# A change to a kernel

A Trainium2 kernel in raw Bass. Each change is traced through the code before it is run; then its result is given, and at the end why.

## The inputs

The reference program's inputs, by name, type and shape:

~~~text
x: float32 [32, 112, 256]
ctx_768: float32 [32, 375, 192]
L0_xattn_Wq: float32 [256, 1024]
L0_xattn_Wkv: float32 [192, 2048]
L0_xattn_Wproj: float32 [1024, 256]
L0_xattn_bproj: float32 [256]
L0_ffn_gate_w: float32 [256, 8]
L0_ffn_gate_up_w: float32 [8, 256, 1024]
L0_ffn_down_w: float32 [8, 512, 256]
~~~

## The kernel

This version passes the check below. Parts that the changes do not touch are left out, as marked.

~~~python
from contextlib import ExitStack
import numpy as np
import concourse.bass as bass
from concourse import mybir
from concourse.alu_op_type import AluOpType as ALU
F32 = mybir.dt.float32
F32R = mybir.dt.float32r
BF16 = mybir.dt.bfloat16
I32 = mybir.dt.int32
U32 = mybir.dt.uint32
ACT = mybir.ActivationFunctionType
AX = mybir.AxisListType
B, LQ, C = 32, 112, 256
LKV, CTX = 375, 192
H, DK = 16, 64
HD = H * DK
P = 128
NP = B // 2
KT, KR = 3, LKV // 3
# ... lines 20 to 25 stand in the diff
G = 4
E, FF = 8, 512
TOK = B * LQ
CAP = TOK // P * P
assert CAP == TOK
STRIDE = CAP + P
NT = (2 * TOK + E * (P - 1)) // P
assert NT % 4 == 3
# ... lines 34 to 58 stand in the diff
    return sum(it[2] != "V" for it in items)
class Ahead:
    def __init__(self, i):
        self.items = START if i is None else LAST if isinstance(i, int) and i == NP - 1 else PAIR
# ... lines 63 to 65 left out
        self.n0 = base * len(START) + k * len(PAIR)
        self.split0 = base * n_split(START) + k * n_split(PAIR)
        self.v0 = base * (len(START) - n_split(START)) + k * (len(PAIR) - n_split(PAIR))
        self.bank0 = base * len(START) % 2
    def at(self, odd, step):
        return [k for k, it in enumerate(self.items) if it[0] == odd and it[1] == step]
    def find(self, odd, kind, a):
        return [k for k, it in enumerate(self.items) if (it[0], it[2], it[3]) == (odd, kind, a)][0]
    def bank(self, k):
        return (self.bank0 + k) % 2
    def made(self, k):
        return self.n0 + k + 1
    def split(self, k):
        return self.split0 + n_split(self.items[:k + 1])
    def values(self, k):
        return self.v0 + k + 1 - n_split(self.items[:k + 1])
    def split_in_pair_before(self, odd, kind, a):
        k = [n for n, it in enumerate(PAIR) if (it[0], it[2], it[3]) == (odd, kind, a)][0]
        return self.split0 - n_split(PAIR[k + 1:])
# ... lines 85 to 87 left out
def known(v):
    return isinstance(v, int)
def there(v, end):
    return not known(v) or 0 <= v < end
# ... lines 92 to 107 left out
def attention_and_experts(nc, x, ctx_in, Wq, Wkv, Wproj, bproj, gate_w, gate_up_w, down_w, out):
# ... lines 109 to 111 left out
    with ExitStack() as stack:
# ... lines 113 to 116 left out
        def sb(name, shape, dt):
            bytes_ = int(np.prod(shape[1:])) * (2 if dt == BF16 else 4)
            t = nc.alloc_sbuf_tensor_at(name, shape, dt, offset=place["at"])
            place["at"] += (bytes_ + 31) // 32 * 32
            assert place["at"] <= base + size, name
            return t
        def sem(name):
            return stack.enter_context(nc.semaphore(name))
        ident = sb("ident", [P, P], F32)
        before = sb("before", [LQ, LQ], BF16)
# ... lines 127 to 143 left out
        WqL = sb("WqL", [P, 2, HD], F32R)
        WkvH = sb("WkvH", [P, 2 * HD], F32R)
        WkvL = sb("WkvL", [P, 2 * HD], F32R)
        WkvT = sb("WkvT", [P, 2 * HD], F32R)
        WkvU = sb("WkvU", [P, 2 * HD], F32R)
        y_sb = sb("y_sb", [KR, 2, KT, 2 * P], F32)
        yA_h = sb("yA_h", [P, 2, LKE], F32R)
        yA_l = sb("yA_l", [P, 2, LKE], F32R)
        yB = sb("yB", [P, 2, LKE], F32R)
        K_h = sb("K_h", [P, NJ, LKE], F32R)
        K_l = sb("K_l", [P, NJ, LKE], F32R)
# ... lines 155 to 161 stand in the diff
        WpH = sb("WpH", [P, NJ, C], F32R)
        WpL = sb("WpL", [P, NJ, C], F32R)
        gw = sb("gw", [P, 2, E], F32)
        bias = sb("bias", [LQ, C], F32)
# ... lines 166 to 172 stand in the diff
        xT_h = sb("xT_h", [P, 2, 2 * LQ], F32R)
        xT_l = sb("xT_l", [P, 2, 2 * LQ], F32R)
# ... lines 175 to 187 left out
        neg_top = sb("neg_top", [LQ, 1], F32)
# ... lines 189 to 232 left out
        banks = [stack.enter_context(nc.psum_tensor(f"bank{k}", [P, 512], F32)) for k in range(8)]
        S_ps, PT_ps, A_ps, O_ps, C_ps = banks[0:2], banks[2:4], banks[4:6], banks[6], banks[7]
# ... lines 235 to 239 left out
        passed = sem("passed")
# ... lines 241 to 245 left out
        made = sem("made")
        hi_done, lo_done = sem("hi_done"), sem("lo_done")
# ... lines 248 to 257 stand in the diff
        st2, ag2, eps2, rs2, hn_done = sem("st2"), sem("ag2"), sem("eps2"), sem("rs2"), sem("hn_done")
        hnT_made, hnT_done = sem("hnT_made"), sem("hnT_done")
        logits_made, top_neg, gates_done = sem("logits_made"), sem("top_neg"), sem("gates_done")
# ... lines 261 to 288 left out
        def load_expert(eng, e):
            eng.dma_start(Wgu[:, e, 1].bitcast(F32), gate_up_w[e].rearrange("(k p) n -> p k n", p=P)).then_inc(wgu_raw[e], 16)
# ... lines 291 to 403 left out
        def _(pool):
# ... lines 405 to 433 left out
            def norm_x(pair):
                pool.wait_ge(ag1, 2 * pair + 2)
                pool.sem_inc(passed, 1)
                pool.tensor_scalar(std1[:, :, 0], mv1[:, :, 1], EPS, None, ALU.add).then_inc(eps1, 1)
                pool.wait_ge(eps1, pair + 1)
# ... lines 439 to 445 stand in the diff
                    pool.tensor_scalar(xn[:, r, :], x_sb[:, r, :], mv1[:, r, 0:1], std1[:, r, 1:2],
                                       ALU.subtract, ALU.mult).then_inc(xn_done, 1)
            norm_x(0)
# ... lines 449 to 452 left out
            pool.tensor_tensor(wp_lo, raw[:, 1, :], wp_hi.bitcast(F32), ALU.subtract).then_inc(wp_done, 1)
            def scatter(b, slot):
# ... lines 455 to 457 left out
                pool.sem_inc(passed, 1)
# ... lines 459 to 461 left out
            def lo_of_expert(e):
                pool.tensor_tensor(Wgu[:, e, 1], Wgu[:, e, 1].bitcast(F32), Wgu[:, e, 0].bitcast(F32),
                                   ALU.subtract).then_inc(wgu_lo[0], 1)
            def split_expert(e):
                pool.wait_ge(wgu_raw[e], 16)
# ... lines 467 to 475 stand in the diff
                            pool.wait_ge(small_in, 32)
                        if not known(b) or b >= 2:
                            pool.wait_ge(x2_done, b - 1)
                        pool.tensor_tensor(x_bias[:, odd, :], x_res[:, odd, :], bias[:], ALU.add).then_inc(xb_done, 1)
                    if there(b - 2, B):
                        scatter(b - 2, odd)
                    if there(b - 1, B):
                        pool.wait_ge(ag2, b)
                        pool.sem_inc(passed, 1)
# ... lines 485 to 490 left out
                        pool.sem_inc(passed, 1)
                        for k, signal in enumerate((hn_done, hn_twin)):
                            pool.tensor_scalar(hn[:, 1 - odd, k, 0:C], x2[:, 1 - odd, :], mv2[:, 0:1], std2[:, 1:2],
                                               ALU.subtract, ALU.mult).then_inc(signal, 1)
                    if known(i) and i == NP and not odd:
                        pool.wait_ge(wgu_hi, 4)
# ... lines 497 to 502 stand in the diff
                        pool.iota(pad_rows[:, :, C:C + 1], [[P, E], [1, 1]], base=2 * TOK, channel_multiplier=1,
                                  allow_small_or_imprecise_dtypes=True).then_inc(pads_ready, 1)
                    if known(i) and i == NP - 1 and odd:
# ... lines 506 to 512 left out
            def four_tiles(i):
                for k in range(4):
                    t = 4 * i + k
                    if there(t - 1, NT):
                        pool.wait_ge(y_done, t)
                        pool.wait_ge(dest_done, t)
                        pool.sem_inc(passed, 1)
# ... lines 520 to 524 left out
        def _(act):
# ... lines 526 to 528 left out
            def evacuate(a, k):
# ... lines 530 to 532 left out
                if kind == "V":
                    half, t = arg
# ... lines 535 to 539 left out
                elif kind == "yT":
                    slot = 0 if step < 0 else odd
                    dst = (yA_h if arg == 0 else yB)[:, slot, 0:LKV]
                    nc.scalar.copy(dst, src[:, 0:LKV]).then_inc(hi_done, 1)
# ... lines 544 to 546 left out
            def hi_of_experts(first, end):
                for e in range(first, end):
                    act.wait_ge(wgu_raw[e], 16)
                    nc.scalar.copy(Wgu[:, e, 0], Wgu[:, e, 1].bitcast(F32)).then_inc(wgu_hi, 1)
# ... lines 551 to 555 left out
            evacuate(a, 2)
            evacuate(a, 3)
# ... lines 558 to 605 stand in the diff
            act.wait_ge(x2_out[0], 16 * NP)
            act.wait_ge(x2_out[1], 16 * NP + 16)
            act.wait_ge(scattered[0], 32 * NP)
            act.wait_ge(scattered[1], 32 * NP)
            def hi_of_rows(t, slot):
                act.wait_ge(hT_made, t + 1)
                nc.scalar.copy(hT_h[:, slot].rearrange("p k n -> p (k n)"), hT_ps[:, 0:2 * P]).then_inc(hT_hi, 1)
# ... lines 613 to 637 left out
        def _(dve):
            def norm_x(pair):
                dve.wait_ge(x_in, 16 * (pair + 1))
                if not known(pair) or pair > 0:
                    dve.wait_ge(xn_done, 2 * pair)
                for r in range(2):
                    nc.vector.bn_stats(stat1[:, r, :], x_sb[:, r, :]).then_inc(st1, 1)
                for r in range(2):
                    dve.wait_ge(st1, 2 * pair + 1 + r)
                    dve.sem_inc(passed, 1)
                    nc.vector.bn_aggr(mv1[:, r, :], stat1[:, r, :]).then_inc(ag1, 1)
            def low_part(a, k):
                odd, step, kind, arg = a.items[k]
                if kind == "V":
                    return
                src = A_ps[a.bank(k)]
                dve.wait_ge(hi_done, a.split(k))
                if kind == "K":
                    lo, ps, hi = K_l[:, arg, :], src[:, 0:LKE], K_h[:, arg, :]
                elif kind == "q":
                    lo, ps, hi = q_l[:, arg, :], src[:, 0:2 * LQ], q_h[:, arg, :]
                elif kind == "yT":
                    slot = 0 if step < 0 else odd
                    if arg == 0:
                        lo, ps, hi = yA_l[:, slot, 0:LKV], src[:, 0:LKV], yA_h[:, slot, 0:LKV]
                    else:
                        lo, ps, hi = yB[CT:P, slot, 0:LKV], src[CT:P, 0:LKV], yB[CT:P, slot, 0:LKV]
                else:
                    lo, hi = xT_l[:, :, arg * LQ:arg * LQ + LQ], xT_h[:, :, arg * LQ:arg * LQ + LQ]
                    ps = src[:, 0:2 * LQ].rearrange("p (k q) -> p k q", k=2)
                nc.vector.tensor_tensor(lo, ps, hi.bitcast(F32), ALU.subtract).then_inc(lo_done, 1)
# ... lines 669 to 671 left out
            norm_x(0)
            dve.wait_ge(w_hi, 1)
            nc.vector.tensor_tensor(WkvL[:], raw[:, 0, :], WkvH[:].bitcast(F32), ALU.subtract).then_inc(w_lo, 1)
            dve.wait_ge(w_hi, 2)
            nc.vector.tensor_tensor(WkvU[:], raw[:, 1, :], WkvT[:].bitcast(F32), ALU.subtract).then_inc(w_lo, 1)
            low_part(a, 2)
            low_part(a, 3)
            dve.wait_ge(w_hi, 3)
            nc.vector.scalar_tensor_tensor(WqL[:].rearrange("p k n -> p (k n)"), raw[:, 0, :], SCALE,
                                           WqH[:].rearrange("p k n -> p (k n)").bitcast(F32),
# ... lines 682 to 697 stand in the diff
                if not known(b) or b >= 2:
                    dve.wait_ge(x2_out[slot], 16 * i)
                nc.vector.tensor_tensor(x2[:, slot, :], C_ps[0:LQ, 0:C], x_bias[:, slot, :], ALU.add).then_inc(x2_done, 1)
                dve.wait_ge(x2_done, b + 1)
                nc.vector.bn_stats(stat2[:], x2[:, slot, :]).then_inc(st2, 1)
                dve.wait_ge(st2, b + 1)
                if not known(b) or b >= 1:
                    dve.wait_ge(hn_twin, b)
                dve.sem_inc(passed, 1)
                nc.vector.bn_aggr(mv2[:], stat2[:]).then_inc(ag2, 1)
            def lo_of_experts(first, end):
                for e in range(first, end):
                    dve.wait_ge(wgu_hi, e - 1)
                    nc.vector.tensor_tensor(Wgu[:, e, 1], Wgu[:, e, 1].bitcast(F32), Wgu[:, e, 0].bitcast(F32),
                                            ALU.subtract).then_inc(wgu_lo[1], 1)
            def choose(b):
                dve.wait_ge(gates_done, b + 1)
                dve.sem_inc(passed, 1)
                nc.vector.max(top[:], gates[:]).then_inc(top_done, 1)
                dve.wait_ge(top_done, b + 1)
                dve.sem_inc(passed, 1)
                nc.vector.max_index(top_i[:], top[:], gates[:]).then_inc(topi_done, 1)
            def mark(b, slot):
                dve.wait_ge(topi_done, b + 1)
                nc.vector.tensor_copy(top_f[:], top_i[:, 0:2]).then_inc(topf_done, 1)
                nc.vector.tensor_reduce(top_sum[:], top[:, 0:2], AX.X, ALU.add).then_inc(tsum_done, 1)
                dve.wait_ge(topf_done, b + 1)
                nc.vector.tensor_tensor(onehot[:], iota_e[0:LQ, :].unsqueeze(1).to_broadcast([LQ, 2, E]),
                                        top_f[:].unsqueeze(2).to_broadcast([LQ, 2, E]),
                                        ALU.is_equal).then_inc(onehot_done, 1)
                dve.wait_ge(tsum_done, b + 1)
                nc.vector.reciprocal(inv_top[:], top_sum[:]).then_inc(tinv_done, 1)
                dve.wait_ge(onehot_done, b + 1)
                nc.vector.tensor_tensor(chosen[:], onehot[:, 0, :], onehot[:, 1, :], ALU.add).then_inc(chosen_done, 1)
                dve.wait_ge(tinv_done, b + 1)
                nc.vector.tensor_scalar(hn[:, slot, :, C + 1], top[:, 0:2], inv_top[:, 0:1], None, ALU.mult).then_inc(kept, 1)
                if not known(b) or b >= 1:
                    dve.wait_ge(next_dest, b)
                nc.vector.tensor_copy(hn[:, slot, :, C], dest[:]).then_inc(kept, 1)
                nc.vector.tensor_scalar(dest[:], dest[:], float(LQ), None, ALU.add).then_inc(next_dest, 1)
            def assign(b, slot):
                dve.wait_ge(counts_made, b + 1)
                nc.vector.tensor_tensor(bin_at[:], C_ps[0:LQ, 0:E], running[0:LQ, :], ALU.add).then_inc(binat_done, 1)
                dve.wait_ge(binat_done, b + 1)
                nc.vector.tensor_tensor(running[:], C_ps[:, E:2 * E], running[:], ALU.add).then_inc(running_done, 1)
                nc.vector.tensor_tensor(picked[:], onehot[:], bin_at[:].unsqueeze(1).to_broadcast([LQ, 2, E]),
                                        ALU.mult).then_inc(picked_done, 1)
                dve.wait_ge(picked_done, b + 1)
                nc.vector.tensor_reduce(rank2[:], picked[:], AX.X, ALU.add).then_inc(rank_done, 1)
# ... lines 747 to 808 stand in the diff
            def step(ins):
                done[0] += 1
# ... lines 811 to 813 left out
            step(nc.vector.tensor_tensor(pad_row[:], iota_p[:], running[:], ALU.add))
            step(nc.vector.tensor_tensor(t_cmp[:], running[:].unsqueeze(2).to_broadcast([P, E, CAP // P]),
                                         iota_tile[:].unsqueeze(1).to_broadcast([P, E, CAP // P]), ALU.is_gt))
            step(nc.vector.tensor_reduce(n_tiles[:], t_cmp[:], AX.X, ALU.add))
            step(nc.vector.tensor_tensor(t_ee[:], n_tiles[:].unsqueeze(1).to_broadcast([P, E, E]), le_mask[:], ALU.mult))
# ... lines 819 to 866 left out
        def _(pe):
            mm = nc.tensor.matmul
            def split_product(dst, pairs):
                todo = [(w, m) for wh, wl, mh, ml in pairs for w, m in ((wh, mh), (wh, ml), (wl, mh))]
                for n, (w, m) in enumerate(todo):
                    last = mm(dst, w, m, start=n == 0, stop=n == len(todo) - 1)
                return last
            def make(a, k, pair):
                odd, step, kind, arg = a.items[k]
                dst = A_ps[a.bank(k)]
                if not a.first or k >= 2:
                    if k >= 2:
                        if a.items[k - 2][2] == "V":
# ... lines 880 to 887 stand in the diff
                    pe.wait_ge(y_in[slot], 32 * (1 if a.first else pair + 2))
                    for t in range(KT):
                        last = nc.tensor.transpose(dst[:, t * KR:t * KR + KR], y_sb[:, slot, t, arg * P:arg * P + P],
                                                   ident[0:KR, 0:KR])
                elif kind == "xT":
                    pe.wait_ge(xn_done, 2 * (0 if a.first else pair + 1) + arg + 1)
                    for t in range(2):
                        last = nc.tensor.transpose(dst[:, t * LQ:t * LQ + LQ], xn[:, arg, t * P:t * P + P],
                                                   ident[0:LQ, 0:LQ])
                elif kind == "K":
                    if arg == 0:
                        pe.wait_ge(lo_done, context_split(a, odd))
                    c = slice(arg * P, arg * P + P)
# ... lines 901 to 907 stand in the diff
                    last = split_product(dst[:, 0:2 * LQ], [(WqH[:, t, c], WqL[:, t, c], xT_h[:, t, :], xT_l[:, t, :])
                                                            for t in range(2)])
                else:
                    half, t = arg
                    if half:
                        slot = odd
                    c = slice(HD + half * 512, HD + half * 512 + 512)
                    last = product_ctx(dst[0:KR, :], c, slot, slice(t * KR, t * KR + KR), False)
                last.then_inc(made, 1)
            def product_ctx(dst, c, slot, rows, weights_stay):
                todo = [(WkvH[:, c], yA_h[:, slot, rows]), (WkvH[:, c], yA_l[:, slot, rows]),
                        (WkvL[:, c], yA_h[:, slot, rows]), (WkvT[:, c], yB[:, slot, rows]),
                        (WkvU[:, c], yB[:, slot, rows])]
                for n, (w, y) in enumerate(todo):
                    last = mm(dst, w if weights_stay else y, y if weights_stay else w,
                              start=n == 0, stop=n == len(todo) - 1)
                return last
            def context_split(a, odd):
                if a.first:
                    return 2
                if odd:
                    return a.split(a.find(0, "yT", 1))
                return a.split_in_pair_before(1, "yT", 1)
            pe.wait_ge(consts, N_CONSTS)
            a = Ahead(None)
            for k in range(len(a.items)):
# ... lines 934 to 1015 stand in the diff
                        last = mm(C_ps[0:LQ, 0:E], hnT[:, t, :], gw[:, t, :], start=t == 0, stop=t == 1)
                    last.then_inc(logits_made, 1)
            def pair(i):
# ... lines 1019 to 1037 stand in the diff
            pe.wait_ge(running_done, B)
            def turn_rows(i, t, slot):
                pe.wait_ge(h_in_ld[slot], 16 * (i + 1))
                for j in range(2):
                    last = nc.tensor.transpose(hT_ps[:, j * P:j * P + P], h_in[:, slot, j * P:j * P + P], ident[:])
                last.then_inc(hT_made, 1)
# ... lines 1044 to 1096 left out
def kernel(**inputs):
# ... lines 1098 to 1101 left out
    for name in _INS:
        a = np.ascontiguousarray(inputs[name])
        arrays[f"in_{name}"] = a
        args.append(nc.dram_tensor(f"in_{name}", a.shape, mybir.dt.from_np(a.dtype), kind="ExternalInput").ap())
# ... lines 1106 to 1109 left out
~~~

## The check

Each version is built for the chip and then run in the instruction-level simulator with its race detector on. The run must end, and the outputs must be finite and agree with the reference within bounds. A version can fail by a data race, a semaphore race, a deadlock, NaN or inf, wrong values, a read of memory that it has not written, or a refusal by the build. The simulator fills memory that was never written with NaN and refuses most reads of bytes that still belong to an earlier tile.

## Change 1, to the kernel above

~~~diff
--- before.py
+++ after.py
@@ -20,6 +20,8 @@
 LKE = LKV + 1
 NJ = HD // P
 HB = H // 2
+HP = H // 2
+HALF = HP // 2
 CT = CTX - P
 EPS = 1e-5
 SCALE = DK ** -0.5
@@ -34,25 +36,23 @@
 IDLE = NT - 2 * TOK // P
 FJ = FF // P
 W = C + 2
-def ahead(odd, step):
-    out = []
-    if step == 0 and odd:
-        out += [("xT", 0), ("xT", 1)]
-    if step % 2 == 1:
-        out.append(("K", step // 2))
-        if odd:
-            out.append(("q", step // 2))
-    if step in (2, 4, 6):
-        out.append(("V", (1, step // 2 - 1)))
-    if step in (10, 12, 14):
-        out.append(("V", (0, step // 2 - 5)))
-    if step == 8:
+def ahead(odd, p):
+    out = [("K", p)]
+    if odd:
+        out.append(("q", p))
+    if p in (1, 2, 3):
+        out.append(("V", (1, p - 1)))
+    if p in (5, 6, 7):
+        out.append(("V", (0, p - 5)))
+    if p in (6, 7) and not odd:
+        out.append(("xT", p - 6))
+    if p == 4:
         out += [("yT", 0), ("yT", 1)]
-    return [(odd, step, kind, a) for kind, a in out]
-PAIR = [it for odd in (0, 1) for s in range(H) for it in ahead(odd, s)]
-assert len(PAIR) % 2 == 0
-START = [(1, -1, "yT", 0), (1, -1, "yT", 1)] + [
-    it for s in range(H) for it in ahead(1, s) if not (it[2] == "V" and it[3][0] == 1)]
+    return [(odd, p, kind, a) for kind, a in out]
+PAIR = [it for odd in (0, 1) for p in range(HP) for it in ahead(odd, p)]
+assert len(PAIR) % 2 == 0 and [it[2] for it in PAIR[-2:]] == ["q", "V"]
+START = [(1, -1, "yT", 0), (1, -1, "yT", 1), (0, 6, "xT", 0), (0, 7, "xT", 1)] + [
+    it for p in range(HP) for it in ahead(1, p) if not (it[2] == "V" and it[3][0] == 1)]
 LAST = [it for it in PAIR if it[2] not in ("q", "xT", "yT") and not (it[0] and it[2] == "K")
         and not (it[0] and it[2] == "V" and it[3][0] == 0)]
 def n_split(items):
@@ -155,7 +155,7 @@
         q_h = sb("q_h", [P, NJ, 2 * LQ], F32R)
         q_l = sb("q_l", [P, NJ, 2 * LQ], F32R)
         V = sb("V", [KR, KT, HD], F32)
-        prob = sb("prob", [LQ, 2, LKV], F32)
+        prob = sb("prob", [LQ, 2, 2, LKV], F32)
         probT = sb("probT", [KR, 2, KT * LQ], F32)
         x_sb = sb("x_sb", [LQ, 2, C], F32)
         assert place["at"] >= shared_from + (E - 1) * 2 * 2 * 2 * FF * 4
@@ -166,7 +166,9 @@
         neg_max = sb("neg_max", [LQ, 2], F32)
         row_sum = sb("row_sum", [LQ, 2, HB], F32)
         inv_sum = sb("inv_sum", [LQ, HB], F32)
-        O_sb = sb("O_sb", [LQ, HD], F32)
+        inv_wide = sb("inv_wide", [LQ, HB * DK], F32)
+        inv_rows = sb("inv_rows", [P, HALF * LQ], F32)
+        O_now = sb("O_now", [P, HALF * LQ], F32)
         OT_h = sb("OT_h", [P, NJ, LQ], F32R)
         OT_l = sb("OT_l", [P, NJ, LQ], F32R)
         xn = sb("xn", [LQ, 2, C], F32)
@@ -248,10 +250,11 @@
         v_done = sem("v_done")
         scores_made, max_done, exp_done = sem("scores_made"), sem("max_done"), sem("exp_done")
         probT_made = sem("probT_made")
-        probT_even, probT_odd = sem("probT_even"), sem("probT_odd")
+        probT_first, probT_second = sem("probT_first"), sem("probT_second")
         pv_made = sem("pv_made")
         inv_done, O_done = sem("inv_done"), sem("O_done")
-        OT_made, OT_hi, OT_lo = sem("OT_made"), sem("OT_hi"), sem("OT_lo")
+        inv_small, inv_turned, inv_out = sem("inv_small"), sem("inv_turned"), sem("inv_out")
+        OT_hi, OT_lo = sem("OT_hi"), sem("OT_lo")
         proj_made, x2_done, x2_out = sem("proj_made"), sem("x2_done"), [sem("x2_out0"), sem("x2_out1")]
         st1, ag1, eps1, rs1, xn_done = sem("st1"), sem("ag1"), sem("eps1"), sem("rs1"), sem("xn_done")
         xb_done = sem("xb_done")
@@ -439,7 +442,7 @@
                 pool.tensor_tensor(std1[:, :, 1], std1[:, :, 0], minus_half[:, 0:2], ALU.pow).then_inc(rs1, 1)
                 if not known(pair) or pair > 0:
                     a = Ahead(pair - 2 if not known(pair) or pair > 1 else None)
-                    pool.wait_ge(made, a.made(a.find(1, "xT", 1)))
+                    pool.wait_ge(made, a.made(a.find(0, "xT", 1)))
                 pool.wait_ge(rs1, pair + 1)
                 pool.sem_inc(passed, 1)
                 for r in range(2):
@@ -467,9 +470,21 @@
                 pool.tensor_copy(Wgu[:, e, 0], Wgu[:, e, 1].bitcast(F32)).then_inc(wgu_hi0, 1)
                 pool.wait_ge(wgu_hi0, e + 1)
                 lo_of_expert(e)
+            def split_O(n, half, b):
+                pool.wait_ge(O_done, n + 1)
+                if not known(b) or b >= 1:
+                    pool.wait_ge(proj_made, b)
+                pool.sem_inc(passed, 1)
+                hi = OT_h[:, HALF * half:HALF * half + HALF, :].rearrange("p j q -> p (j q)")
+                lo = OT_l[:, HALF * half:HALF * half + HALF, :].rearrange("p j q -> p (j q)")
+                pool.tensor_copy(hi, O_now[:]).then_inc(OT_hi, 1)
+                pool.wait_ge(OT_hi, n + 1)
+                pool.tensor_tensor(lo, O_now[:], hi.bitcast(F32), ALU.subtract).then_inc(OT_lo, 1)
             def pair(i):
                 for odd in (0, 1):
                     b = 2 * i + odd
+                    if there(b - 1, B):
+                        split_O(2 * b - 1, 1, b - 1)
                     if there(b, B):
                         pool.wait_ge(xres_in[odd], 16 * (i + 1))
                         if known(b) and b == 0:
@@ -497,6 +512,8 @@
                         lo_of_expert(5)
                     if not odd and (not known(i) or i + 1 < NP):
                         norm_x(i + 1)
+                    if there(b, B):
+                        split_O(2 * b, 0, b)
                     if known(i) and i == NP - 1 and not odd:
                         split_expert(0)
                         pool.wait_ge(idle_out, 16 * IDLE)
@@ -558,48 +575,55 @@
             hi_of_weight(WqH[:].rearrange("p k n -> p (k n)"), 0, 2, SCALE)
             for k in range(4, len(a.items)):
                 evacuate(a, k)
+            def weights_of(g, p, r):
+                head = 2 * p + r
+                act.wait_ge(max_done, 2 * g + r + 1)
+                if not known(g) or g >= 2:
+                    act.wait_ge(probT_made, 2 * (g - 2) + r + 1)
+                nc.scalar.activation(prob[:, p % 2, r, :], S_ps[r][0:LQ, 0:LKV], ACT.Exp,
+                                     bias=neg_max[:, r:r + 1],
+                                     accum_out=row_sum[:, head // HB, head % HB:head % HB + 1]).then_inc(exp_done, 1)
+            def copy_inverses(n):
+                act.wait_ge(inv_turned, n + 1)
+                if not known(n) or n >= 1:
+                    act.wait_ge(O_done, n)
+                nc.scalar.copy(inv_rows[:], C_ps[:, 0:HALF * LQ]).then_inc(inv_out, 1)
             def pair(i):
                 a = Ahead(i) if there(i, NP) else None
                 for odd in (0, 1):
                     b = 2 * i + odd
-                    for s in range(H):
-                        g = H * b + s
-                        items = a.at(odd, s) if a else []
-                        short = items[:1] if s in (0, 8) else []
-                        for k in short:
+                    for p in range(HP):
+                        g = HP * b + p
+                        items = a.at(odd, p) if a else []
+                        if there(g, B * HP):
+                            weights_of(g, p, 0)
+                        for k in items[:1]:
                             evacuate(a, k)
-                        if there(g, B * H):
-                            act.wait_ge(max_done, g + 1)
+                        if there(g - 1, B * HP):
+                            act.wait_ge(probT_made, 2 * (g - 1) + 1)
                             if not known(g) or g >= 2:
-                                act.wait_ge(probT_made, g - 1)
-                            nc.scalar.activation(prob[:, s % 2, :], S_ps[s % 2][0:LQ, 0:LKV], ACT.Exp,
-                                                 bias=neg_max[:, s % 2:s % 2 + 1],
-                                                 accum_out=row_sum[:, s // HB, s % HB:s % HB + 1]).then_inc(exp_done, 1)
-                        for k in items[len(short):1]:
+                                act.wait_ge(pv_made, g - 1)
+                            nc.scalar.copy(probT[:, 0, :], PT_ps[0][0:KR, 0:KT * LQ]).then_inc(probT_first, 1)
+                        if there(g, B * HP):
+                            weights_of(g, p, 1)
+                        for k in items[1:3]:
                             evacuate(a, k)
-                        if s % 2 == 1 and there(g - 1, B * H):
-                            act.wait_ge(probT_made, g)
-                            if not known(g) or g >= 3:
-                                act.wait_ge(pv_made, g - 2)
-                            nc.scalar.copy(probT[:, 0, :], PT_ps[0][0:KR, 0:KT * LQ]).then_inc(probT_even, 1)
-                        if known(i) and i == NP and not odd and s == 1:
-                            act.wait_ge(pv_made, B * H)
-                            for e in range(4, E):
-                                load_expert(act, e)
-                        if s in (3, 11) and there(b - (s == 3), B):
-                            half = s == 3
-                            n = 2 * (b - half) + half
-                            act.wait_ge(OT_made, n + 1)
-                            nc.scalar.copy(OT_h[:, 4 * half:4 * half + 4, :].rearrange("p j q -> p (j q)"),
-                                           C_ps[:, 0:4 * LQ]).then_inc(OT_hi, 1)
-                        for k in items[1:]:
+                        if p == 0 and there(b - 1, B):
+                            copy_inverses(2 * b - 1)
+                        if p == 4 and there(b, B):
+                            copy_inverses(2 * b)
+                        for k in items[3:]:
                             evacuate(a, k)
-                        if s == 13 and there(b - 1, B):
+                        if p == 6 and there(b - 1, B):
                             act.wait_ge(top_neg, b)
                             nc.scalar.activation(gates[:], C_ps[0:LQ, 0:E], ACT.Exp,
                                                  bias=neg_top[:, 0:1]).then_inc(gates_done, 1)
-                        if known(i) and i == NP and not odd and s in (3, 13):
-                            hi_of_experts(*((2, 7) if s == 3 else (7, E)))
+                        if known(i) and i == NP and not odd and p == 0:
+                            act.wait_ge(pv_made, B * HP)
+                            for e in range(4, E):
+                                load_expert(act, e)
+                        if known(i) and i == NP and not odd and p in (1, 6):
+                            hi_of_experts(*((2, 7) if p == 1 else (7, E)))
             over_pairs(act, pair)
             act.wait_ge(plan, N_PLAN)
             act.wait_ge(counts_made, B)
@@ -682,16 +706,20 @@
                                            ALU.mult, ALU.subtract).then_inc(w_lo, 1)
             for k in range(4, len(a.items)):
                 low_part(a, k)
-            def invert_sums(n, k):
+            def invert_sums(n, half):
                 dve.wait_ge(exp_done, HB * n + HB)
-                nc.vector.reciprocal(inv_sum[:], row_sum[:, k, :]).then_inc(inv_done, 1)
-            def normalise(n, k):
-                dve.wait_ge(inv_done, n + 1)
-                dve.wait_ge(pv_made, HB * n + HB)
-                nc.vector.tensor_tensor(O_sb[:, k * 512:k * 512 + 512].rearrange("p (h d) -> p h d", h=HB),
-                                        O_ps[0:LQ, :].rearrange("p (h d) -> p h d", h=HB),
-                                        inv_sum[:].unsqueeze(2).to_broadcast([LQ, HB, DK]),
-                                        ALU.mult).then_inc(O_done, 1)
+                if not known(n) or n >= 1:
+                    dve.wait_ge(inv_turned, n)
+                nc.vector.reciprocal(inv_sum[:], row_sum[:, half, :]).then_inc(inv_small, 1)
+                dve.wait_ge(inv_small, n + 1)
+                nc.vector.tensor_copy(inv_wide[:].rearrange("p (h d) -> p h d", h=HB),
+                                      inv_sum[:].unsqueeze(2).to_broadcast([LQ, HB, DK])).then_inc(inv_done, 1)
+            def normalise(n):
+                dve.wait_ge(inv_out, n + 1)
+                dve.wait_ge(pv_made, HALF * n + HALF)
+                if not known(n) or n >= 1:
+                    dve.wait_ge(OT_lo, n)
+                nc.vector.tensor_tensor(O_now[:], O_ps[:, 0:HALF * LQ], inv_rows[:], ALU.mult).then_inc(O_done, 1)
             def residual(i, b, slot):
                 dve.wait_ge(proj_made, b + 1)
                 dve.wait_ge(xb_done, b + 1)
@@ -747,62 +775,59 @@
                 dve.wait_ge(rank_done, b + 1)
                 nc.vector.scalar_tensor_tensor(bin_row[:, slot, :], top_f[:], float(STRIDE), rank2[:],
                                                ALU.mult, ALU.add).then_inc(row_done, 1)
+            def most(g, r):
+                dve.wait_ge(scores_made, 2 * g + r + 1)
+                nc.vector.tensor_reduce(neg_max[:, r:r + 1], S_ps[r][0:LQ, 0:LKV],
+                                        AX.X, ALU.max, negate=True).then_inc(max_done, 1)
             def pair(i):
                 a = Ahead(i) if there(i, NP) else None
                 for odd in (0, 1):
                     b = 2 * i + odd
-                    for s in range(H):
-                        g = H * b + s
-                        if s == 2 and there(b - 1, B):
-                            normalise(2 * b - 1, 1)
-                        if s == 10 and there(b, B):
-                            normalise(2 * b, 0)
-                        if there(g, B * H):
-                            dve.wait_ge(scores_made, g + 1)
-                            nc.vector.tensor_reduce(neg_max[:, s % 2:s % 2 + 1], S_ps[s % 2][0:LQ, 0:LKV],
-                                                    AX.X, ALU.max, negate=True).then_inc(max_done, 1)
-                        if s == 15 and there(b - 1, B):
-                            mark(b - 1, 1 - odd)
-                        if s == 1 and there(b - 1, B):
+                    for p in range(HP):
+                        g = HP * b + p
+                        if p == 0 and there(b - 1, B):
                             invert_sums(2 * b - 1, 1)
-                        if s == 9 and there(b, B):
+                        if p == 4 and there(b, B):
                             invert_sums(2 * b, 0)
-                        if s == 1 and there(b - 2, B):
+                        if there(g, B * HP):
+                            for r in range(2):
+                                most(g, r)
+                        if p == 1 and there(b - 1, B):
+                            normalise(2 * b - 1)
+                        if p == 5 and there(b, B):
+                            normalise(2 * b)
+                        if p == 2 and there(b - 2, B):
                             assign(b - 2, odd)
-                        items = a.at(odd, s) if a else []
+                        if p == 3 and there(b - 1, B):
+                            residual(i, b - 1, 1 - odd)
+                        if p == 7 and there(b - 1, B):
+                            choose(b - 1)
+                        items = a.at(odd, p) if a else []
                         for k in items[:1]:
                             low_part(a, k)
-                        if s % 2 == 0 and there(g - 1, B * H):
-                            dve.wait_ge(probT_made, g)
-                            if not known(g) or g >= 3:
-                                dve.wait_ge(pv_made, g - 2)
-                            nc.vector.tensor_copy(probT[:, 1, :], PT_ps[1][0:KR, 0:KT * LQ]).then_inc(probT_odd, 1)
-                        if s in (3, 11) and there(b - (s == 3), B):
-                            half = int(s == 3)
-                            dve.wait_ge(OT_hi, 2 * (b - half) + half + 1)
-                            nc.vector.tensor_tensor(OT_l[:, 4 * half:4 * half + 4, :].rearrange("p j q -> p (j q)"),
-                                                    C_ps[:, 0:4 * LQ],
-                                                    OT_h[:, 4 * half:4 * half + 4, :].rearrange("p j q -> p (j q)").bitcast(F32),
-                                                    ALU.subtract).then_inc(OT_lo, 1)
-                        if known(i) and i == NP and not odd and s == 3:
+                        if there(g - 1, B * HP):
+                            dve.wait_ge(probT_made, 2 * (g - 1) + 2)
+                            if not known(g) or g >= 2:
+                                dve.wait_ge(pv_made, g - 1)
+                            nc.vector.tensor_copy(probT[:, 1, :], PT_ps[1][0:KR, 0:KT * LQ]).then_inc(probT_second, 1)
+                        for k in items[1:3]:
+                            low_part(a, k)
+                        if known(i) and i == NP and not odd and p == 1:
                             lo_of_experts(2, 4)
-                        if s == 5 and there(b - 1, B):
-                            residual(i, b - 1, 1 - odd)
-                            if known(b) and b == B:
-                                lo_of_experts(4, 5)
-                        if s == 8 and there(b - 1, B):
+                        if known(i) and i == NP and not odd and p == 3:
+                            lo_of_experts(4, 5)
+                        if p == 0 and there(b - 2, B):
+                            mark(b - 2, odd)
+                        if p == 1 and not odd and (not known(i) or i + 1 < NP):
+                            norm_x(i + 1)
+                        if p == 5 and there(b - 1, B):
                             dve.wait_ge(hnT_made, b)
                             nc.vector.tensor_copy(hnT[:].rearrange("p k q -> p (k q)"), C_ps[:, 0:2 * LQ]).then_inc(hnT_done, 1)
-                        if s == 12 and not odd and (not known(i) or i + 1 < NP):
-                            norm_x(i + 1)
-                        if there(b - 1, B):
-                            if s == 13:
-                                dve.wait_ge(logits_made, b)
-                                nc.vector.tensor_reduce(neg_top[:], C_ps[0:LQ, 0:E], AX.X, ALU.max,
-                                                        negate=True).then_inc(top_neg, 1)
-                            if s == 14:
-                                choose(b - 1)
-                        for k in items[1:]:
+                        if p == 6 and there(b - 1, B):
+                            dve.wait_ge(logits_made, b)
+                            nc.vector.tensor_reduce(neg_top[:], C_ps[0:LQ, 0:E], AX.X, ALU.max,
+                                                    negate=True).then_inc(top_neg, 1)
+                        for k in items[3:]:
                             low_part(a, k)
             over_pairs(dve, pair)
             done = [0]
@@ -880,8 +905,10 @@
                             pe.wait_ge(v_done, a.values(k - 2))
                         else:
                             pe.wait_ge(lo_done, a.split(k - 2))
+                    elif k == 1:
+                        pe.wait_ge(v_done, a.v0)
                     else:
-                        pe.wait_ge(lo_done, a.split0 - 1 + k)
+                        pe.wait_ge(lo_done, a.split0)
                 slot = 1 - odd
                 if kind == "yT":
                     slot = 0 if step < 0 else odd
@@ -901,7 +928,7 @@
                     last = product_ctx(dst[:, 0:LKE], c, slot, slice(0, LKE), True)
                 elif kind == "q":
                     if arg == 0:
-                        pe.wait_ge(lo_done, a.split(a.find(1, "xT", 1)))
+                        pe.wait_ge(lo_done, a.split(a.find(0, "xT", 1)))
                         if a.first:
                             pe.wait_ge(w_lo, 3)
                     c = slice(arg * P, arg * P + P)
@@ -934,82 +961,94 @@
                 if k == 4:
                     pe.wait_ge(w_lo, 2)
                 make(a, k, None)
-            def scores(a, i, odd, s, g):
-                j, r = s // 2, s % 2
-                if r == 0:
+            def scores(a, odd, p, g):
+                if odd:
+                    pe.wait_ge(lo_done, a.split(a.find(0, "K", p)))
+                else:
+                    pe.wait_ge(lo_done, a.split_in_pair_before(1, "q", p))
+                if not known(g) or g >= 1:
+                    pe.wait_ge(exp_done, 2 * g)
+                q = slice(odd * LQ, odd * LQ + LQ)
+                todo = [(q_h, K_h), (q_h, K_l), (q_l, K_h)]
+                for n, (w, m) in enumerate(todo):
+                    for r in range(2):
+                        rows = slice(r * DK, r * DK + DK)
+                        last = mm(S_ps[r][0:LQ, 0:LKE], w[rows, p, q], m[rows, p, :],
+                                  start=n == 0, stop=n == len(todo) - 1)
+                        if n == len(todo) - 1:
+                            last.then_inc(scores_made, 1)
+            def turn_prob(p, g):
+                pe.wait_ge(exp_done, 2 * g + 2)
+                if not known(g) or g >= 1:
+                    pe.wait_ge(probT_first, g)
+                    pe.wait_ge(probT_second, g)
+                for r in range(2):
+                    for t in range(KT):
+                        last = nc.tensor.transpose(PT_ps[r][0:KR, t * LQ:t * LQ + LQ],
+                                                   prob[:, p % 2, r, t * KR:t * KR + KR], ident[0:LQ, 0:LQ])
+                    last.then_inc(probT_made, 1)
+            def weigh(a, odd, p, g, n):
+                if p == 0:
+                    if not known(n) or n >= 1:
+                        pe.wait_ge(O_done, n)
                     if odd:
-                        pe.wait_ge(lo_done, a.split(a.find(0, "K", j)))
-                    else:
-                        pe.wait_ge(lo_done, a.split_in_pair_before(1, "q", j))
-                if not known(g) or g >= 2:
-                    pe.wait_ge(exp_done, g - 1)
-                rows = slice(r * DK, r * DK + DK)
-                q = slice(odd * LQ, odd * LQ + LQ)
-                split_product(S_ps[r][0:LQ, 0:LKE], [(q_h[rows, j, q], q_l[rows, j, q], K_h[rows, j, :],
-                                                      K_l[rows, j, :])]).then_inc(scores_made, 1)
-            def turn_prob(i, odd, s, g):
-                k, nth = (s - 1) % 2, 8 * (2 * i + odd) + (s - 1) // 2
-                pe.wait_ge(exp_done, g + 1)
-                if not known(g) or g >= 2:
-                    pe.wait_ge(probT_odd if k else probT_even, nth)
-                for t in range(KT):
-                    last = nc.tensor.transpose(PT_ps[k][0:KR, t * LQ:t * LQ + LQ],
-                                               prob[:, k, t * KR:t * KR + KR], ident[0:LQ, 0:LQ])
-                last.then_inc(probT_made, 1)
-            def weigh(a, i, odd, s, g):
-                k, nth, head = s % 2, 8 * (2 * i + odd) + (s - 2) // 2, (s - 2) % H
-                if head % HB == 0:
-                    if not known(g) or g >= HB:
-                        pe.wait_ge(O_done, 2 * (2 * i + odd) + head // HB)
-                    if head:
-                        pe.wait_ge(v_done, a.values(a.find(odd, "V", (1, KT - 1))))
-                    elif odd:
                         pe.wait_ge(v_done, a.values(a.find(0, "V", (0, KT - 1))))
                     else:
                         pe.wait_ge(v_done, a.values_in_pair_before(1, "V", (0, KT - 1)))
-                pe.wait_ge(probT_odd if k else probT_even, nth + 1)
+                if p == HALF:
+                    pe.wait_ge(O_done, n)
+                    pe.wait_ge(v_done, a.values(a.find(odd, "V", (1, KT - 1))))
+                pe.wait_ge(probT_first, g + 1)
+                pe.wait_ge(probT_second, g + 1)
+                c = p % HALF * LQ
                 for t in range(KT):
-                    last = mm(O_ps[0:LQ, head % HB * DK:head % HB * DK + DK], probT[:, k, t * LQ:t * LQ + LQ],
-                              V[:, t, head * DK:head * DK + DK], start=t == 0, stop=t == KT - 1)
+                    for r in range(2):
+                        last = mm(O_ps[r * DK:r * DK + DK, c:c + LQ],
+                                  V[:, t, (2 * p + r) * DK:(2 * p + r) * DK + DK],
+                                  probT[:, r, t * LQ:t * LQ + LQ], start=t == 0, stop=t == KT - 1)
                 last.then_inc(pv_made, 1)
-            def turn_O(half):
-                for j in range(4):
+            def turn_inverses(n):
+                pe.wait_ge(inv_done, n + 1)
+                for j in range(HALF):
                     last = nc.tensor.transpose(C_ps[:, j * LQ:j * LQ + LQ],
-                                               O_sb[:, (4 * half + j) * P:(4 * half + j) * P + P], ident[0:LQ, 0:LQ])
-                last.then_inc(OT_made, 1)
-            def after_attention(b, s, odd):
-                if s == 1 and there(b - 2, B):
+                                               inv_wide[:, j * P:j * P + P], ident[0:LQ, 0:LQ])
+                last.then_inc(inv_turned, 1)
+            def after_attention(b, p, odd):
+                if p == 0 and there(b - 1, B):
+                    if not known(b) or b >= 2:
+                        pe.wait_ge(gates_done, b - 1)
+                    turn_inverses(2 * b - 1)
+                if p == 1 and there(b - 2, B):
                     pe.wait_ge(chosen_done, b - 1)
                     pe.wait_ge(gates_done, b - 1)
+                    if there(b - 1, B):
+                        pe.wait_ge(inv_out, 2 * b)
                     mm(C_ps[0:LQ, 0:E], before[:], chosen[:], start=True, stop=True)
                     mm(C_ps[:, E:2 * E], ones[:], chosen[:], start=True, stop=True).then_inc(counts_made, 1)
-                if s == 3 and there(b - 1, B):
-                    pe.wait_ge(O_done, 2 * b)
+                if p == 2 and there(b - 1, B):
+                    pe.wait_ge(OT_lo, 2 * b)
+                    pe.wait_ge(inv_out, 2 * b)
                     if not known(b) or b >= 2:
                         pe.wait_ge(running_done, b - 1)
-                    turn_O(1)
-                if s == 5 and there(b - 1, B):
-                    pe.wait_ge(OT_lo, 2 * b)
                     if known(b) and b == 1:
                         pe.wait_ge(wp_done, 2)
                     split_product(C_ps[0:LQ, 0:C], [(OT_h[:, j, :], OT_l[:, j, :], WpH[:, j, :], WpL[:, j, :])
                                                     for j in range(NJ)]).then_inc(proj_made, 1)
-                if s == 8 and there(b - 1, B):
+                if p == 4 and there(b, B):
+                    if not known(b) or b >= 1:
+                        pe.wait_ge(x2_done, b)
+                    turn_inverses(2 * b)
+                if p == 5 and there(b - 1, B):
                     pe.wait_ge(x2_done, b)
+                    if there(b, B):
+                        pe.wait_ge(inv_out, 2 * b + 1)
                     pe.wait_ge(hn_done, b)
                     for t in range(2):
                         last = nc.tensor.transpose(C_ps[:, t * LQ:t * LQ + LQ], hn[:, 1 - odd, 0, t * P:t * P + P],
                                                    ident[0:LQ, 0:LQ])
                     last.then_inc(hnT_made, 1)
-                if s == 11 and there(b, B):
-                    pe.wait_ge(O_done, 2 * b + 1)
-                    if not known(b) or b >= 1:
-                        pe.wait_ge(hnT_done, b)
-                    turn_O(0)
-                if s == 13 and there(b - 1, B):
+                if p == 6 and there(b - 1, B):
                     pe.wait_ge(hnT_done, b)
-                    if there(b, B):
-                        pe.wait_ge(OT_lo, 2 * b + 1)
                     if known(b) and b == 1:
                         pe.wait_ge(small_in, 32)
                     for t in range(2):
@@ -1019,19 +1058,22 @@
                 a = Ahead(i) if there(i, NP) else None
                 for odd in (0, 1):
                     b = 2 * i + odd
-                    for s in range(H):
-                        g = H * b + s
-                        if there(g, B * H):
-                            scores(a, i, odd, s, g)
-                        items = a.at(odd, s) if a else []
+                    for p in range(HP):
+                        g = HP * b + p
+                        if there(g, B * HP):
+                            scores(a, odd, p, g)
+                        items = a.at(odd, p) if a else []
                         for k in items[:1]:
                             make(a, k, i)
-                        if there(g - 1, B * H):
-                            turn_prob(i, odd, s, g - 1)
-                        after_attention(b, s, odd)
-                        if there(g - 2, B * H):
-                            weigh(a, i, odd, s, g - 2)
-                        for k in items[1:]:
+                        if there(g - 1, B * HP):
+                            turn_prob((p - 1) % HP, g - 1)
+                        for k in items[1:3]:
+                            make(a, k, i)
+                        after_attention(b, p, odd)
+                        if there(g - 1, B * HP):
+                            n = 2 * b + (p - 1) // HALF
+                            weigh(a, odd, (p - 1) % HP, g - 1, n)
+                        for k in items[3:]:
                             make(a, k, i)
             over_pairs(pe, pair)
             pe.wait_ge(plan, N_PLAN)
~~~

### Trace

1. The diff in order.
 - `ahead`, `PAIR`, `START`: eight head-pair steps replace sixteen, and xT moves to the even section (p 6, 7).
 - `prob` gains an r axis. `O_sb` goes; `inv_wide`, `inv_rows` and `O_now` come.
 - Semaphores: `probT_first/second`, `inv_small`, `inv_turned`, `inv_out` replace `probT_even/odd` and `OT_made`.
 - Pool: the `norm_x` wait finds xT at odd=0, and `split_O` is new.
 - ACT: `weights_of`, `copy_inverses`, new pair loop.
 - DVE: `invert_sums`, `normalise`, `most`, new order, `mark(b-2)` at p 0.
 - PE: `make` waits, `scores`, `turn_prob`, `weigh`, `turn_inverses`, and the bank 7 (`C_ps`) order.

2. Item lists. Even steps have 1,2,2,2,3,2,3,3 items = 18. Odd steps have 2,3,3,3,4,3,3,3 = 24. That is 42, even, ending q, V, so the assert holds. START has 4 + 8 K + 8 q + 3 V + 2 yT = 25 and also ends q, V. For item 0 the bank's previous user is q, the last split item, and the wait is `lo_done, a.split0`. For item 1 it is the last V: `v_done, a.v0`. Both counts fit. LAST keeps even K and V plus odd V(1,*), so every `find` in its odd section succeeds. All three engines walk `[:1]`, `[1:3]`, `[3:]` in one order.

3. Does moving xT overwrite live data? The readers of `xT_h` are the odd-section q products and the xT item's own low part on DVE, which the first q product waits for. At even p 6 the evacuation waits for `made`, and PE matmuls complete in order, so those reads are over. `norm_x(i+1)` waits for the xT made in `Ahead(i-1)`, which read the old `xn`. The xT at even p 6 needs `xn_done` 2(i+1)+1, given by the same section's `norm_x(i+1)`. No overwrite.

4. Scores. g=0 has no `exp_done` wait. g=1 waits `exp_done` 2, and g=127 would wait 254. Both S banks and both `neg_max` columns are free once both exponentials of g-1 are complete, and each exponential waited for its max. Row tile 0 always writes bank S0 and row tile 1 bank S1, so the two-row-tiles-in-one-bank hazard does not arise. The interleaved groups sit in different banks.

5. Probabilities. `prob[:, p % 2, r]` at g waits `probT_made` 2(g-2)+r+1, exactly the transpose of its last content. `turn_prob(g-1)` waits `exp_done` 2g and g-1 on both copy semaphores. The copies into `probT` wait `pv_made` g-1, the product of g-2. At g=1 nothing earlier exists. At g=B*HP the guards still run turn and weigh for the last pair.

6. `weigh` puts two open groups in bank 6: `O_ps[r * DK:r * DK + DK, c:c + LQ]`. Does one start clear the other's bits? The Trainium skill's PSUM page gives the zero region as bank × quadrants written. r=0 takes quadrants 0 and 1, r=1 takes 2 and 3, so neither clears the other. A later column's start clears bits only, over finished columns. Shapes: stationary [125,64], moving [125,112], output [64,112], all F32. Both contract over the same full row span, so these are column tiles.

7. Half numbers. At p=0, `(p - 1) // HALF` is -1, n=2b-1; p=1..4 give 2b; p=5..7 give 2b+1. The first weigh of b waits `O_done` 2b (DVE p 1); pair 4, issued at p 5, waits 2b+1 (DVE p 5). `normalise(2b)` needs `pv_made` 8b+4, reached at PE p 4. V(1,0) is made at p 1, after the last pair of b-1 was weighed at p 0; V(0,0) at p 5, after pairs 0..3. Evacuation after `made` is therefore safe. Lines 535-539 are not shown.

8. Inverses. `inv_wide` holds 8 heads × 64. Transpose j gives rows 0-63 = head 2j and 64-127 = head 2j+1 at columns j*112, the `O_ps` layout. The 448 columns fit a bank, and all 128 rows are written before `normalise` reads them. `inv_sum` and `inv_wide` are rewritten after `inv_turned` n, `inv_rows` after `O_done` n, `O_now` after `OT_lo` n. The same-engine read of `inv_sum` waits `inv_small`.

9. Bank 7.
 - p 0 turn: waits `gates_done` b-1.
 - p 1 counts: waits `inv_out` 2b.
 - p 2 projection: waits `running_done` b-1 and `inv_out` 2b.
 - p 4 turn: waits `x2_done` b.
 - p 5 hn: waits `inv_out` 2b+1.
 - p 6 logits: waits `hnT_done` b.
 b=1, p 0 skips the gates wait. Is ACT's read of inverse 0 ordered there? `normalise(0)` waited `inv_out` 1 on DVE before `invert_sums(1)`, whose `inv_done` 2 the PE awaits. Closed through the DVE queue. At b=B+1, p 1 has no inverse, and `gates_done` B covers the last read.

10. `split_O` on Pool uses SBUF only, with the copy and subtract forms already used for Wgu. Half 1 of b-1 waits `proj_made` b-1; half 0 of b waits `proj_made` b. The subtract waits `OT_hi` n+1, and PE's `OT_lo` 2b covers both halves, hi and lo.

11. Cycle hunt, section b. DVE p 0 inverts from finished exponentials; PE turns; ACT copies, needing only `O_done` 2b-1. DVE p 1 normalises; Pool splits; PE p 2 projects after DVE p 2 `assign`, fed by counts at PE p 1 and `mark(b-2)` at DVE p 0. DVE p 3 takes the residual; Pool hn follows; PE p 5 transposes. ACT's gates at p 6 precede `choose` at DVE p 7. PE's third item waits for the first item's low part, which DVE does before anything needing that third item. No cycle. `norm_x(i+1)` on DVE now precedes `residual`; the x load that feeds it is in left-out lines, so a cycle through the sync queue cannot be ruled out.

12. `mark` moved. `top` and `top_i` stay untouched from p 7 to the next p 7, and `top_f` is rewritten only after `assign`. `mark(B-1)` runs at b=B+1, before `assign`.

13. Space. Growth is 2048+1792+1792-4096 plus about 3008 for `prob`, near 4.5 KB. The total cannot be formed. ACT's expert loads wait `pv_made` B*HP, the new final count of 256.

14. Weighing. No fault appears in the printed lines. The riskiest new access is the reuse of bank 7 for the inverses, closed by `pe.wait_ge(inv_out, 2 * b)` and, at b=1, by the DVE chain. Residual doubts are the unseen x load order and the space total. The forecast is a pass.

Verdict before the run: it passes the check (chance of passing: 77 in 100).

### Result

The version passed the check. It also gave the right result on a Trainium2 chip.

## Why change 1 passed

A near version failed with a data race:

~~~text
PsumBankConflict: PSUM bank conflict (core 0): PE WRITE(bank5) and the earlier Activation READ(bank5) both use PSUM bank 5, partitions 0-31, and nothing orders them: the earlier instruction is Activation instruction #27 and engine PE is only synchronized with Activation instructions through #26.
Prior Instruction I-1157 : ACT TensorCopy wait:S[made]>=24 out=[dt.float32r@q_h_77_set+1568:[[1792, 128], [1, 224]]] in=[dt.float32@bank5_set:[[512, 128], [1, 224]]]  update:S[hi_done]++1
[cut]
~~~

From that version to this one:

~~~diff
--- before.py
+++ after.py
@@ -51,5 +51,5 @@
     return [(odd, p, kind, a) for kind, a in out]
 PAIR = [it for odd in (0, 1) for p in range(HP) for it in ahead(odd, p)]
-assert len(PAIR) % 2 == 0
+assert len(PAIR) % 2 == 0 and [it[2] for it in PAIR[-2:]] == ["q", "V"]
 START = [(1, -1, "yT", 0), (1, -1, "yT", 1), (0, 6, "xT", 0), (0, 7, "xT", 1)] + [
     it for p in range(HP) for it in ahead(1, p) if not (it[2] == "V" and it[3][0] == 1)]
@@ -906,6 +906,8 @@
                         else:
                             pe.wait_ge(lo_done, a.split(k - 2))
+                    elif k == 1:
+                        pe.wait_ge(v_done, a.v0)
                     else:
-                        pe.wait_ge(lo_done, a.split0 - 1 + k)
+                        pe.wait_ge(lo_done, a.split0)
                 slot = 1 - odd
                 if kind == "yT":
~~~

The weakest place is the handover from one item list to the next in banks 4 and 5. `START` has 25 items and, like `PAIR`, now ends q, V. The first `Ahead(0)` item has `bank0` = 1, so it writes bank 5, last used by `START` item 23: q with arg 7.

The near version waited `lo_done, a.split0 - 1 + k`. At k = 0 that is one short of the last q's low part, because the final V never increments `lo_done`. The message shows this pair: the ACT copy waits `S[made]>=24` and writes `q_h` at +1568 = 7 × 224, reading bank 5, unordered with the PE write. Here `pe.wait_ge(lo_done, a.split0)` covers it, since `low_part` first waits `hi_done` and then reads the same bank. At k = 1 the bank's last user is the V, covered by `pe.wait_ge(v_done, a.v0)`; the near version had no such wait, but PE's `exp_done` wait in `scores` at p 1 already covered the V's evacuation there.

In the kernel before the change the lists ended K, q, so `split0 - 1 + k` was exact. The rule is in the message; the PSUM page also forbids two engines on one bank and quadrant at once.

The trace in hindsight. The forecast was right. Step 2 decided it: it noted that both lists end q, V and matched item 0 to `lo_done, a.split0` and item 1 to `v_done, a.v0`, the exact place where the near version raced. Recounted: 18 + 24 = 42 items, 25 in `START`, 4544 bytes of growth, a final `pv_made` of 256. Step 11 left the x load order open and step 13 the space total; both rested on left-out lines, and the result settles both for this version. Step 7 named lines 535-539 as not shown.

To carry over. When a reordering changes which item kinds end a list whose items alternate between two PSUM banks, recompute for each of the next list's first two items which item last used its bank, and wait on that item kind's own semaphore at that item's count.
